# A change to a kernel

A Trainium2 kernel in raw Bass. Each change is traced through the code before it is run; then its result is given, and at the end why.

## The inputs

From the reference program:

~~~python
kernel_name = 'mk_seq_postln_d1_jaxref_r8_e10f01'
~~~

The reference program's inputs, by name, type and shape:

~~~text
L0_attn_x: float32 [8, 512, 128]
L0_attn_Wq: float32 [128, 128]
L0_attn_bq: float32 [128]
L0_attn_Wk: float32 [128, 128]
L0_attn_bk: float32 [128]
L0_attn_Wv: float32 [128, 128]
L0_attn_bv: float32 [128]
L0_attn_Wo: float32 [128, 128]
L0_attn_bo: float32 [128]
L0_attn_phase_modulators: float32 [16, 16]
L0_attn_interference_weights: float32 [16]
L0_ffn_index_b: int32 [256]
L0_ffn_index_t: int32 [256]
L0_ffn_sw1: float32 [64, 128]
L0_ffn_sb1: float32 [64]
L0_ffn_sw2: float32 [64, 128]
L0_ffn_sb2: float32 [64]
L0_ffn_sw3: float32 [128, 64]
L0_ffn_sb3: float32 [128]
L0_ffn_s_ln_g: float32 [64]
L0_ffn_s_ln_b: float32 [64]
L0_ffn_sg_w: float32 [1, 128]
L0_ffn_sg_b: float32 [1]
L0_ffn_eg_w: float32 [8, 128]
L0_ffn_eg_b: float32 [8]
L0_ffn_exp_bias: float32 [8]
L0_ffn_ew1: float32 [8, 64, 128]
L0_ffn_eb1: float32 [8, 64]
L0_ffn_ew2: float32 [8, 64, 128]
L0_ffn_eb2: float32 [8, 64]
L0_ffn_ew3: float32 [8, 128, 64]
L0_ffn_eb3: float32 [8, 128]
L0_ffn_sel_ln_g: float32 [64]
L0_ffn_sel_ln_b: float32 [64]
~~~

## The kernel

This version passes the check below. Parts that the changes do not touch are left out, as marked.

~~~python
from contextlib import ExitStack
import numpy as np
import concourse.bass as bass
from concourse import mybir
ALU = mybir.AluOpType
ACT = mybir.ActivationFunctionType
AX = mybir.AxisListType
F32 = mybir.dt.float32
F32R = mybir.dt.float32r
I32 = mybir.dt.int32
I16 = mybir.dt.int16
BF16 = mybir.dt.bfloat16
P = 128
B, S, E = 8, 512, 128
H, D = 16, 8
W = 16
HID = 64
EXPERTS = 8
M = 256
NB = 4
NG = B // NB
T = S // P
GT = NB * T
NT = B * T
UNITS = NG * H
L = 32
SCALE = float(1.0 / np.sqrt(D))
EPS = 1e-5
MAGIC = float(1.5 * 2 ** 23)
TWO_PI_PARTS = (6.28125, 0.0019350051879882812, 3.019916050561733e-07)
RSQRT_MAGIC = float(0x5f3759df)
NEWTON_STEPS = 3
SLOTS = 3
W_GROUPS = [(0, 3), (3, 3), (6, 3), (9, 3), (12, 3), (15, 1)]
DVE_KT = 2
X_BATCHES = 2
X_COLS = X_BATCHES * S
PIECES = DVE_KT * NB // X_BATCHES
LOG2_E = float(np.log2(np.e))
BIASED_MAGIC = float(1.5 * 2 ** 23 + 127)
LOWEST_Y = -126.0
EXP2 = (1.0000000005541674, 0.6931472057372656, 0.24022646890630472, 0.05550328776967869, 0.009618488957523083,
        0.00133999312182961, 0.00015345811891707452)
PART_LINKS = (0, 4, 7, 9)
PIECE_STEPS = {0: (0, 0), 2: (0, 1), 3: (0, 2), 4: (1, 0), 5: (1, 1), 7: (1, 2), 8: (2, 0), 9: (2, 1), 10: (2, 2),
               11: (3, 0), 12: (3, 1), 13: (3, 2)}
PRODUCT_STEPS = {4: 0, 8: 1, 11: 2, 15: 3}
NWG = len(W_GROUPS)
FIRST_OF = {w0: g for g, (w0, n) in enumerate(W_GROUPS)}
LAST_OF = {w0 + n - 1: g for g, (w0, n) in enumerate(W_GROUPS)}
SLOT_OF = {w: w - w0 for w0, n in W_GROUPS for w in range(w0, w0 + n)}
R_S = 3 * D
R_AUG = R_S + 2
HIGH_BITS = -4096
PREP_LINKS = 6
A = D + 1
VPAD = (SLOTS - 1) * A
LOOP_TILES, LOOP_CHUNKS = 2, GT // 2
TAIL_TILES, TAIL_CHUNKS = 4, GT // 4
HALF = TAIL_CHUNKS // 2
KERR = 2.7e-18 * 1e6
COS_ONE = 2.0 ** -12 / KERR * 0.99
B_LINKS = 5
E_LOADS = 16 * 11
ALL_STORED = 16 * (1 + LOOP_CHUNKS + 2)
MOE_DONE = 7
FF_STEPS = {12: 1, 13: 2, 15: 3, 16: 4, 23: 5, 27: 5.5, 28: 6, 29: 7}
FF_EXP_STEP = 20
def postln_kernel(nc, a):
    with ExitStack() as ctx:
        def sb(name, shape, dt=F32):
            return ctx.enter_context(nc.sbuf_tensor(name, shape, dt))
        def sem(name):
            return ctx.enter_context(nc.semaphore(name))
        x_group = sb("x_group", [P, NB * S])
        comb = sb("comb", [P, NT, E])
        s_t = sb("s_t", [P, 2, T * NB * S])
        x_rows = s_t[:, 1, 0:NT * E].rearrange("p (j e) -> p j e", e=E)
        probs = sb("probs", [P, 2, T * NB * S])
        weighted = sb("weighted", [P, W, GT * D])
        x_next = weighted[:].rearrange("p w n -> p (w n)")
        o_sb = sb("o_sb", [P, 2, S])
        q_t = sb("q_t", [P, S])
        k_t = sb("k_t", [P, S])
        v_t = sb("v_t", [P, S])
        q_s = sb("q_s", [P, S], F32R)
        k_s = sb("k_s", [P, S], F32R)
        low_rows = sb("low_rows", [P, 2, 2])
        m_pad = sb("m_pad", [P, T, P])
        v_pad = sb("v_pad", [P, 2, GT, A + 2 * VPAD])
        r_z = sb("r_z", [P, GT * SLOTS])
        x_y = sb("x_y", [P, X_COLS])
        x_p = sb("x_p", [P, X_COLS])
        x_2k = sb("x_2k", [P, X_COLS], BF16)
        c2_last = sb("c2_last", [P, H])
        high = o_sb
        ident = sb("ident", [P, P])
        w_qkv = sb("w_qkv", [P, 3, E])
        b_qkv = sb("b_qkv", [P, 3, H])
        w_head = sb("w_head", [P, 2, 3, L])
        b_head = sb("b_head", [P, 2, 3])
        c2 = sb("c2", [P, W, H])
        c2_head = sb("c2_head", [P, 2, W])
        iw = sb("iw", [P, W])
        half_pi = sb("half_pi", [P, 1])
        pm = probs[:, 1, 0:4 * W * H].rearrange("p (k n) -> p k n", k=4)
        w_o = sb("w_o", [P, E])
        sw12 = comb[:, NT - 1, :]
# ... lines 109 to 113 left out
        class Chunk:
            WIDTHS = (E, E, E, E, E, HID, HID, 6, 1, 1, 1, 1, 1)
            def __init__(self, k, buffers):
                self.k, self.buffers = k, buffers
                (self.xr, self.xb, self.tt, self.y, self.x1, self.u, self.e,
                 self.stats, self.mean, self.var, self.rstd, self.nt, self.shift) = buffers
                self.h, self.x1b = self.xr, self.y
            def part(self, t0, k):
                return Chunk(k, [b[:, t0:t0 + k, :] for b in self.buffers])
        def new_chunk(k, take):
            return Chunk(k, [take(k * n).rearrange("p (k n) -> p k n", k=k) for n in Chunk.WIDTHS])
        loop_memory = sb("loop_memory", [P, LOOP_TILES * sum(Chunk.WIDTHS)])
        loop_taken = [0]
        def from_loop_memory(n):
            loop_taken[0] += n
            return loop_memory[:, loop_taken[0] - n:loop_taken[0]]
# ... lines 130 to 135 left out
        def scratch(n):
            taken[0] += n
            return flat_s[:, taken[0] - n:taken[0]]
        MT = M // P
        EC = EXPERTS * HID // P
        tail_taken = [0]
        def from_tail_memory(n):
            if tail_taken[0] + n > 2 * T * NB * S:
                return scratch(n)
            tail_taken[0] += n
            return flat_probs[:, tail_taken[0] - n:tail_taken[0]]
# ... lines 147 to 154 left out
        G = 1 + EXPERTS
# ... lines 156 to 180 left out
        psum = ctx.enter_context(nc.psum_tensor("psum", [P, 8, S], F32))
# ... lines 182 to 184 left out
        ff_bank = psum[:, 3, :]
        def products_of(wg):
            return psum[:, 7, :] if wg == NWG - 1 else o_ps[wg % 2]
        names = ("x_loaded x2_loaded sw3_zeroed w_loaded ffw_loaded pm_loaded xg_loaded masks_zeroed b_loaded masks_ready low_step xn_stored m_ready "
# ... lines 189 to 201 left out
        def on_all(ap, n):
            return ap.rearrange("(o n) -> o n", o=1).broadcast_to([P, n])
        def chunk_of(c):
            return tail.part(c * TAIL_TILES, TAIL_TILES), LOOP_CHUNKS + c, GT + c * TAIL_TILES
        def tail_bank(stage, c):
            return psum[:, {1: (0, 1, 2, 3), 2: (4, 5, 6, 7), 3: (0, 1, 2, 3), 4: (4, 5, 6, 7), 6: (0, 1, 2, 3), 7: (7, 0, 1, 2)}[stage][c], :]
        def one_way(eng):
            eng.wait_ge(s["flag_ready"], 1)
            return eng.value_load(flag[0:1, 0:1], min_val=0, max_val=1)
        class Linked:
            def __init__(self, dve, chain, base):
                self.dve, self.chain, self.base, self.n = dve, chain, base, 0
            def __call__(self, ins):
                self.n += 1
                ins.then_inc(self.chain, 1)
                self.dve.wait_ge(self.chain, self.base + self.n)
        C_WAVE = 12
        C_TILE = W * C_WAVE
        C_UNIT = T * C_TILE
# ... lines 221 to 254 left out
        def cos_act(act):
            with act.Fori(0, UNITS) as u:
                for qt in range(T):
                    with act.Fori(0, W) as w:
                        t1 = (u * T + qt) * W + w + 1
                        act.wait_ge(s["c_angle"], t1)
                        nc.scalar.activation(wave[2], wave[1], ACT.Sin, bias=half_pi[:, 0:1], scale=-1.0).then_inc(s["c_cos"], 1)
                        act.wait_ge(s["c_max"], t1)
                        for b in range(NB):
                            last = nc.scalar.activation(wave[3][:, b, :], wave[2][:, b, :], ACT.Exp, bias=cos_small[:, 0, b:b + 1],
                                                        accum_out=cos_small[:, 1, b:b + 1])
                        last.then_inc(s["c_exp"], 1)
        def cos_dve(dve):
            with dve.Fori(0, UNITS) as u:
# ... lines 269 to 275 left out
                for qt in range(T):
# ... lines 277 to 280 left out
                    with dve.Fori(0, W) as w:
# ... lines 282 to 291 left out
                        link(nc.vector.scalar_tensor_tensor(out=wave[1], in0=wave[1], scalar=-1.0, in1=wave[1],
                                                            op0=ALU.mult, op1=ALU.max))
                        nc.vector.tensor_scalar(wave[1], wave[1], float(np.pi), None, ALU.min).then_inc(s["c_angle"], 1)
                        dve.wait_ge(s["c_cos"], t1)
                        link(nc.vector.tensor_tensor(wave[2], wave[2], wave[0], ALU.mult))
                        nc.vector.tensor_reduce(cos_small[:, 0, :], wave[2], AX.X, ALU.max, negate=True).then_inc(s["c_max"], 1)
                        dve.wait_ge(s["c_exp"], t1)
                        link(nc.vector.reciprocal(cos_small[:, 2, :], cos_small[:, 1, :]))
# ... lines 300 to 319 left out
        def _(sp):
            sp.dma_start(x_rows[:, 0:GT, :], x_dram[:, 0:GT, :]).then_inc(s["x_loaded"], 16)
            for i, name in enumerate(("L0_attn_bq", "L0_attn_bk", "L0_attn_bv")):
                sp.dma_start(b_rows[:, i, :], on_all(a[name], E)).then_inc(s["b_loaded"], 16)
            sp.dma_start(x_rows[:, GT:NT, :], x_dram[:, GT:NT, :]).then_inc(s["x2_loaded"], 16)
            for i, name in enumerate(("L0_ffn_index_b", "L0_ffn_index_t")):
                sp.dma_start(index[:, i, :], a[name].rearrange("(j p) -> p j", p=P), allow_slow_non_contiguous=True) \
                    .then_inc(s["i_loaded"], 16)
            sp.wait_ge(s["sw3_zeroed"], 1)
            for dst, name in ((w_o[:], "L0_attn_Wo"), (sw12[0:HID, :], "L0_ffn_sw1"), (sw12[HID:P, :], "L0_ffn_sw2"),
                              (sw3[:, 0, 0, :], "L0_ffn_sw3"), (sw3[:, 1, 1, :], "L0_ffn_sw3")):
                sp.dma_start(dst, a[name]).then_inc(s["ffw_loaded"], 16)
            for i, at, name, n in ((BO, 0, "L0_attn_bo", E), (SB12, 0, "L0_ffn_sb1", HID), (SB12, HID, "L0_ffn_sb2", HID),
                                   (SB3, 0, "L0_ffn_sb3", E), (LN_S, 0, "L0_ffn_s_ln_g", HID), (LN_S, HID, "L0_ffn_s_ln_b", HID),
                                   (LN_X, 0, "L0_ffn_sel_ln_g", HID), (LN_X, HID, "L0_ffn_sel_ln_b", HID)):
                sp.dma_start(rows[:, i, at:at + n], on_all(a[name], n)).then_inc(s["ffw_loaded"], 16)
            sp.wait_ge(s["x_copied"], NT // 4)
            sp.dma_start(a["x_next"], x_next).then_inc(s["xn_stored"], 16)
            sp.wait_ge(s["xn_stored"], 16)
            fast = one_way(sp)
            with sp.If(fast == 1):
                sp.wait_ge(s["proj_done"], H)
                sp.dma_start(x_group[:], a["x_next"]).then_inc(s["xg_loaded"], 16)
            with sp.Else():
                sp.wait_ge(s["c_proj"], H)
                sp.dma_start(x_group[:], a["x_next"]).then_inc(s["xg_loaded"], 16)
            with sp.Fori(0, LOOP_CHUNKS) as k:
                tile = bass.ds(k * LOOP_TILES, LOOP_TILES)
                sp.dma_start(loop_chunk.xr, x_dram[:, tile, :]).then_inc(s["xr_loaded"], 16)
                sp.wait_ge(s["x1_ready"], k + 1)
                sp.dma_start(x1_dram[:, tile, :], loop_chunk.x1).then_inc(s["x1_stored"], 16)
                sp.wait_ge(s["y2_ready"], k + 2)
                sp.dma_start(out_dram[:, tile, :], loop_chunk.y).then_inc(s["out_stored"], 16)
            with sp.If(fast == 1):
                sp.wait_ge(s["proj_done"], UNITS + 1)
                sp.dma_start(x_bo, x_dram[:, GT:NT, :]).then_inc(s["xr_loaded"], 16)
            with sp.Else():
                sp.wait_ge(s["c_proj"], UNITS)
                sp.dma_start(x_bo, x_dram[:, GT:NT, :]).then_inc(s["xr_loaded"], 16)
            sp.wait_ge(s["e_zeroed"], 1)
            for dst, src in ((ew[:, 0, :, :], a["L0_ffn_ew1"].rearrange("(c e) h d -> (e h) c d", c=EC)),
                             (ew[:, 1, :, :], a["L0_ffn_ew2"].rearrange("(c e) h d -> (e h) c d", c=EC)),
                             (ew[:, 2, :, :].rearrange("p c (e h) -> p (c e) h", h=HID), a["L0_ffn_ew3"].rearrange("e d h -> d e h")),
                             (gate_rows[0:1, :], a["L0_ffn_sg_w"]), (gate_rows[1:G, :], a["L0_ffn_eg_w"]),
                             (ew_t[0:EXPERTS, 3 * EC, :], a["L0_ffn_eb3"]),
                             (gate_b[:, 0:1], on_all(a["L0_ffn_sg_b"], 1)), (gate_b[:, 1:G], on_all(a["L0_ffn_eg_b"], EXPERTS)),
                             (gate_b[:, G:G + EXPERTS], on_all(a["L0_ffn_exp_bias"], EXPERTS)),
                             (eb12[:, 0, :], on_all(a["L0_ffn_eb1"].rearrange("e h -> (e h)"), EXPERTS * HID)),
                             (eb12[:, 1, :], on_all(a["L0_ffn_eb2"].rearrange("e h -> (e h)"), EXPERTS * HID))):
                sp.dma_start(dst, src).then_inc(s["e_loaded"], 16)
            for ready, act_ready, dram, src, stored in (("x1_ready", "x1_act", x1_dram, rest.x1, "x1_stored"),
                                                        ("y2_ready", "y2_act", out_dram, rest.y, "out_stored")):
                n = HALF * TAIL_TILES
                sp.wait_ge(s[ready], LOOP_CHUNKS + HALF + (1 if ready == "y2_ready" else 0))
                sp.dma_start(dram[:, GT:GT + n, :], src[:, 0:n, :]).then_inc(s[stored], 16)
                sp.wait_ge(s[act_ready], TAIL_CHUNKS - HALF)
                sp.dma_start(dram[:, GT + n:NT, :], src[:, n:GT, :]).then_inc(s[stored], 16)
            sp.wait_ge(s["x1_stored"], ALL_STORED)
            sp.wait_ge(s["out_stored"], ALL_STORED)
        @block.gpsimd
        def _(pool):
# ... lines 381 to 385 left out
            def stage(n, p, done=s["staged"]):
                h = n % H
                for part in range(3):
                    m = 2 if part else 3
                    nc.gpsimd.tensor_copy(w_head[:, p, 0:m, part * D:(part + 1) * D], w_qkv[:, 0:m, bass.ds(h * D, D)])
                nc.gpsimd.tensor_copy(b_head[:, p, :], b_qkv[:, :, bass.ds(h, 1)])
                nc.gpsimd.tensor_copy(c2_head[:, p, :], c2[:, :, bass.ds(h, 1)]).then_inc(done, 1)
            def add_rows(ch, k, loaded):
                pool.wait_ge(s["xr_loaded"], loaded)
                nc.gpsimd.tensor_tensor(ch.xb, ch.xr, rows[:, BO:BO + 1, :].broadcast_to([P, ch.k, E]), ALU.add) \
                    .then_inc(s["xb_ready"], 1)
            def add_sb3(ch, k, ready=None):
                pool.wait_ge(*(ready or (s["x1_ready"], k + 1)))
                nc.gpsimd.tensor_tensor(ch.x1b, ch.x1, rows[:, SB3:SB3 + 1, :].broadcast_to([P, ch.k, E]), ALU.add) \
                    .then_inc(s["x1b_ready"], 1)
# ... lines 401 to 454 left out
        def _(act):
# ... lines 456 to 460 left out
            act.wait_ge(s["c2_step"], 6)
            nc.scalar.activation(pm[:, 3, :], pm[:, 2, :], ACT.Sin, bias=half_pi[:, 0:1], scale=-1.0).then_inc(s["cos_done"], 1)
            act.preload_act_table(ACT.Exp)
            act.wait_ge(s["x_loaded"], 16)
            act.wait_ge(s["x2_loaded"], 16)
            for j in range(NT):
                last = nc.scalar.activation(x_squares[:, j, :], x_rows[:, j, :], ACT.Square, accum_out=x_sq[:, j:j + 1])
            last.then_inc(s["x_squared"], 1)
            for kt in range(1, T, 2):
                act.wait_ge(s["st_done"], kt + 1)
                nc.scalar.activation(s_t[:, 0, kt * NB * S:(kt + 1) * NB * S], psum[:, 4:8, :].rearrange("p b q -> p (b q)"),
                                     ACT.Copy).then_inc(s["st_shared"], 1)
            act.wait_ge(s["st_shared"], T // 2)
            def exp_of_h(ch, k):
                act.wait_ge(s["ff_dve4"], k + 1)
                nc.scalar.activation(ch.e, ch.h[:, :, 0:HID], ACT.Exp, scale=-1.0).then_inc(s["ff_exp"], 1)
            fast = one_way(act)
            with act.If(fast == 1):
                for g in range(NG):
                    with act.Fori(g * H // 2, (g + 1) * H // 2) as i:
                        for p in range(2):
                            u = i * 2 + p
                            act.wait_ge(s["st_copied"], u * T + T)
                            act.wait_ge(s["staged"], u + 1)
                            for w in range(W):
                                if g == 1 and p * W + w == FF_EXP_STEP:
                                    exp_of_h(loop_chunk, i - H // 2)
                                act.wait_ge(s["pv_done"], u * W + (w + 1))
                                n0 = DVE_KT * NB * S if w == W - 1 else 0
                                nc.scalar.activation(probs[:, w % 2, n0:], s_t[:, p, n0:], ACT.Exp,
                                                     scale=c2_head[:, p, w:w + 1]).then_inc(s["exp_done"], 1)
            with act.Else():
                cos_act(act)
                with act.Fori(0, LOOP_CHUNKS) as k:
                    exp_of_h(loop_chunk, k)
            def copy_tile(stage, c, done, n=TAIL_TILES):
                ch, k, t0 = chunk_of(c)
                act.wait_ge(s[f"ff_pe{stage}"], k + 1)
                nc.scalar.activation(ch.tt[:, 0:n, :].rearrange("p k e -> p (k e)"), tail_bank(stage, c)[:, 0:n * E], ACT.Copy) \
                    .then_inc(s[done], 1)
            def scale_tiles(src, dst, chunks, done):
                for c in chunks:
                    for j in range(c * TAIL_TILES, (c + 1) * TAIL_TILES):
                        last = nc.scalar.activation(dst[:, j, :], src[:, j, :], ACT.Identity, bias=tail.shift[:, j, :],
                                                    scale=tail.rstd[:, j, :])
                    last.then_inc(s[done], 1)
            for c in range(TAIL_CHUNKS):
# ... lines 508 to 518 left out
            act.wait_ge(s["m_dve"], 2)
            nc.scalar.activation(gates, gates, ACT.Exp, scale=-1.0).then_inc(s["m_act"], 1)
            act.wait_ge(s["m_dve"], 3)
            nc.scalar.activation(moe.e, moe.h[:, :, 0:HID], ACT.Exp, scale=-1.0).then_inc(s["m_act"], 1)
            act.wait_ge(s["m_dve"], 4)
            nc.scalar.activation(pair, pair, ACT.Exp).then_inc(s["m_act"], 1)
            act.wait_ge(s["ln_ready"], 2)
            scale_tiles(tail.u, tail.u, range(0, HALF), "u_act")
# ... lines 527 to 530 left out
        def in_parts(link, which, done):
            for i, src, dst in which:
                last = nc.vector.tensor_scalar(high[:, i, :].bitcast(I32), src[:].bitcast(I32), HIGH_BITS, None, ALU.bitwise_and)
            link(last)
            for i, src, dst in which:
                last = nc.vector.tensor_scalar(high[:, i, :], high[:, i, :], low_rows[:, i, 1:2], None, ALU.mult)
            link(last)
            for i, src, dst in which:
                last = nc.vector.scalar_tensor_tensor(out=dst[:], in0=src[:], scalar=low_rows[:, i, 0:1], in1=high[:, i, :],
                                                      op0=ALU.mult, op1=ALU.add)
            last.then_inc(done, 1)
        def piece_dve(dve, piece, part, u, p, h):
            n = u * PIECES + piece
            link = Linked(dve, s["piece_chain"], n * PART_LINKS[3] + PART_LINKS[part])
            a = [c * (-1) ** i for i, c in enumerate(EXP2)]
            def horner(*coefficients):
                for c in coefficients:
                    link(nc.vector.scalar_tensor_tensor(out=x_p[:], in0=x_p[:], scalar=c, in1=x_y[:], op0=ALU.add, op1=ALU.mult))
            if part == 0:
                scores = s_t[:, p, piece * X_COLS:(piece + 1) * X_COLS]
                link(nc.vector.tensor_scalar(x_y[:], scores, c2_last[:, bass.ds(h, 1)], LOWEST_Y, ALU.mult, ALU.max))
                dve.wait_ge(s["piece_used"], n + 1)
                link(nc.vector.tensor_scalar(x_p[:], x_y[:], BIASED_MAGIC, None, ALU.add))
                low_halves = x_p[:].bitcast(I16).rearrange("p (n o) -> p n o", o=2)[:, :, 0:1]
                nc.vector.tensor_scalar(x_2k[:].bitcast(I16).rearrange("p (n o) -> p n o", o=1), low_halves, 7, None,
                                        ALU.logical_shift_left)
                link(nc.vector.scalar_tensor_tensor(out=x_y[:], in0=x_p[:], scalar=BIASED_MAGIC, in1=x_y[:],
                                                    op0=ALU.subtract, op1=ALU.subtract))
                link(nc.vector.tensor_scalar(x_p[:], x_y[:], a[6], None, ALU.mult))
            if part == 1:
                horner(a[5], a[4], a[3])
            if part == 2:
                horner(a[2], a[1])
                nc.vector.scalar_tensor_tensor(out=x_p[:], in0=x_p[:], scalar=a[0], in1=x_2k[:],
                                               op0=ALU.add, op1=ALU.mult).then_inc(s["piece_ready"], 1)
            assert PART_LINKS[part] + link.n == PART_LINKS[part + 1]
        def piece_pe(pe, piece, u, p):
            pe.wait_ge(s["piece_ready"], u * PIECES + (piece + 1))
            if piece == 0:
                pe.wait_ge(s["o_copied"], u * NWG + 2)
            kt, b0 = piece * X_BATCHES // NB, piece * X_BATCHES % NB
            for i in range(X_BATCHES):
                b = b0 + i
                last = nc.tensor.matmul(products_of(NWG - 1)[L * b:L * b + SLOTS * A, :], v_pad[:, p, b * T + kt, VPAD:VPAD + SLOTS * A],
                                        x_p[:, i * S:(i + 1) * S], start=(kt == 0), stop=False)
            last.then_inc(s["piece_used"], 1)
        def prep_pe(pe, step, n, p, group, first=False):
            def banks(j):
                return psum[:, 4:8, :] if first and j % 2 else prep
            if step == 1:
                pe.wait_ge(s["staged"], n + 1)
                if not first:
                    pe.wait_ge(s["st_copied"], n * T)
                if not first:
                    pe.wait_ge(s["xg_loaded"], group * 16 + 16)
                for i in range(3):
                    for b in range(NB):
                        last = nc.tensor.matmul(prep[L * b:L * b + L, i, :], w_head[:, p, i, :],
                                                x_group[:, b * S:(b + 1) * S], start=True, stop=True)
                last.then_inc(s["proj_done"], 1)
            if 2 <= step < 2 + T:
                qt = step - 2
                if qt == 0 or (first and qt == 1):
                    pe.wait_ge(s["qkv_ready"], n + 1)
                else:
                    pe.wait_ge(s["max_done"], n * T + (qt - 1 if first else qt))
                for b in range(NB):
                    last = nc.tensor.matmul(banks(qt)[:, b, :], q_s[L * b:L * b + R_S, qt * P:(qt + 1) * P],
                                            k_s[L * b:L * b + R_S, :], start=True, stop=True)
                last.then_inc(s["scores_done"], 1)
            if step == 2 + T:
                pe.wait_ge(s["m_ready"], n + 1)
                for qt in range(T):
                    nc.tensor.transpose(prep[:, 1, qt * P:(qt + 1) * P], v_t[:, qt * P:(qt + 1) * P], ident[:])
                for qt in range(T):
                    last = nc.tensor.transpose(prep[:, 0, qt * P:(qt + 1) * P], m_pad[:, qt, :], ident[:])
                last.then_inc(s["mrow_done"], 1)
            if 4 + T <= step < 4 + 2 * T:
                kt = step - 4 - T
                if kt == 0 or (first and kt == 1):
                    pe.wait_ge(s["qa_ready"], n + 1)
                elif first:
                    pe.wait_ge(s["st_shared" if kt % 2 else "st_copied"], kt // 2)
                else:
                    pe.wait_ge(s["st_copied"], n * T + kt)
                for b in range(NB):
                    last = nc.tensor.matmul(banks(kt)[:, b, :], k_s[L * b:L * b + R_AUG, kt * P:(kt + 1) * P],
                                            q_s[L * b:L * b + R_AUG, :], start=True, stop=True)
                last.then_inc(s["st_done"], 1)
        def prep_dve(dve, step, n, p, first=False):
            def banks(j):
                return psum[:, 4:8, :] if first and j % 2 else prep
# ... lines 623 to 630 left out
            if 2 <= step < 2 + T:
                qt = step - 2
                dve.wait_ge(s["scores_done"], n * T + (qt + 1))
                nc.vector.tensor_reduce(m_pad[:, qt, :].rearrange("p (b l) -> p b l", l=L)[:, :, R_S:R_S + 1],
                                        banks(qt), AX.X, ALU.max, negate=True).then_inc(s["max_done"], 1)
                if qt == T - 1:
                    dve.wait_ge(s["max_done"], n * T + T)
# ... lines 638 to 647 left out
            if 4 + T <= step < 4 + 2 * T:
                kt = step - 4 - T
                if not (first and kt % 2):
                    dve.wait_ge(s["st_done"], n * T + (kt + 1))
                    nc.vector.tensor_copy(s_t[:, p, kt * NB * S:(kt + 1) * NB * S],
                                          banks(kt).rearrange("p b q -> p (b q)")) \
                        .then_inc(s["st_copied"], 1 + T // 2 if first and kt == T - 2 else 1)
        def tile_of(bank, j, n=E):
            return bank[:, j * E:j * E + n]
# ... lines 657 to 687 left out
        def silu_times(link, ch):
            nc.vector.tensor_tensor(ch.u, ch.h[:, :, 0:HID], ch.h[:, :, HID:E], ALU.mult)
            link(nc.vector.tensor_scalar(ch.e, ch.e, 1.0, None, ALU.add))
            link(nc.vector.reciprocal(ch.e, ch.e))
            link(nc.vector.tensor_tensor(ch.u, ch.u, ch.e, ALU.mult))
        def tile_stats(ch, src):
            for j in range(ch.k):
                last = nc.vector.bn_stats(ch.stats[:, j, :], src[:, j, :])
            return last
# ... lines 697 to 712 left out
        def scaled(ch, src, dst):
            for j in range(ch.k):
                last = nc.vector.tensor_scalar(dst[:, j, :], src[:, j, :], ch.mean[:, j, :], ch.rstd[:, j, :],
                                               ALU.subtract, ALU.mult)
            return last
        def normalised(link, ch, src, n, dst, done=None):
            link(tile_stats(ch, src))
            rstd_of(link, ch, n)
            last = scaled(ch, src, dst)
            if done is not None:
                last.then_inc(done, 1)
            else:
                link(last)
# ... lines 726 to 762 left out
        CHUNK_LINKS = 2 * LINKS_2 + LINKS_5
        STAGES = (1, 2, 3, 4, 5, 5.5, 6, 7)
        def experts_weights_pe(pe):
            pe.wait_ge(s["e_loaded"], E_LOADS)
            for i in range(3):
                for c in range(EC):
                    nc.tensor.transpose(tile_of(psum[:, i, :], c), ew[:, i, c, :], ident[:])
            nc.tensor.transpose(psum[:, 3, 0:G], gate_rows[0:G, :], ident[0:G, 0:G]).then_inc(s["ew_turned"], 1)
# ... lines 771 to 787 left out
        def experts_turn_pe(pe):
            pe.wait_ge(s["m_dve"], 5)
            nc.tensor.transpose(tile_of(psum[:, 6, :], 0), moe.u[:, 0:MT, :].rearrange("p a h -> p (a h)"), ident[:])
            for j in range(MT):
                for c in range(EC):
                    nc.tensor.transpose(tile_of(psum[:, 4 + j, :], c), zx[:, j, c, :], ident[:])
                last = nc.tensor.transpose(tile_of(psum[:, 6, :], 1 + j), zx[:, j, EC, :], ident[:])
            last.then_inc(s["m_pe"], 1)
        def experts_down_pe(pe):
            pe.wait_ge(s["m_dve"], 6)
            for j in range(MT):
                nc.tensor.matmul(tile_of(psum[:, 3, :], j), moe.tt[:, 0, :], sw3_t[:, j, :], start=True, stop=True)
            for j in range(MT):
                for c in range(EC + 1):
                    last = nc.tensor.matmul(tile_of(psum[:, 3, :], MT + j), zx_t[:, j, c, :], ew_t[:, 2 * EC + c, :],
                                            start=(c == 0), stop=(c == EC))
            last.then_inc(s["m_pe"], 1)
        def wide(ap, n):
            return ap.broadcast_to([P, MT, n])
        def two(bank):
            return bank[:, 0:MT * E].rearrange("p (j e) -> p j e", e=E)
        mask = chosen.rearrange("p j (e o) -> p j e o", o=1).broadcast_to([P, MT, EXPERTS, HID])
        def experts_hidden_dve(dve, link):
            def by_expert(ap):
                return ap.rearrange("p j (e h) -> p j e h", h=HID)
# ... lines 813 to 842 left out
            link(nc.vector.tensor_reduce(best, pair, AX.X, ALU.max))
            nc.vector.tensor_tensor(pair, pair, best.broadcast_to([P, MT, 2]), ALU.subtract).then_inc(s["m_dve"], 1)
            dve.wait_ge(s["m_act"], 2)
            silu_times(link, moe)
# ... lines 847 to 861 left out
        def experts_sum_dve(dve, link):
            dve.wait_ge(s["m_pe"], 5)
            link(nc.vector.tensor_tensor(moe.xb[:, 0:MT, :], two(psum[:, 3, :]), wide(rows[:, SB3:SB3 + 1, :], E), ALU.add))
            for j in range(MT):
                last = nc.vector.scalar_tensor_tensor(out=moe.xb[:, j, :], in0=moe.xb[:, j, :], scalar=pair[:, j, 0:1],
                                                      in1=moe.x1[:, j, :], op0=ALU.mult, op1=ALU.add)
            link(last)
            for j in range(MT):
                last = nc.vector.scalar_tensor_tensor(out=moe.xb[:, j, :], in0=tile_of(psum[:, 3, :], MT + j), scalar=pair[:, j, 1:2],
                                                      in1=moe.xb[:, j, :], op0=ALU.mult, op1=ALU.add)
            link(last)
# ... lines 873 to 875 left out
            def src(stage, c):
                return tail_bank(stage, c).rearrange("p (k e) -> p k e", e=E)
            def shifts(ch):
                nc.vector.scalar_tensor_tensor(out=ch.shift, in0=ch.mean, scalar=-1.0, in1=ch.rstd,
                                               op0=ALU.mult, op1=ALU.mult).then_inc(s["ln_ready"], 1)
# ... lines 881 to 938 left out
        def _(pe):
            def turn_x(g):
                pe.wait_ge(s["x_loaded" if g == 0 else "x2_loaded"], 16)
                for q in range(4):
                    n = g * 4 + q
                    if q >= 2:
                        pe.wait_ge(s["x_copied"], n - 1)
                    for j in range(4):
                        last = nc.tensor.transpose(psum[:, 4 + q % 2, j * P:(j + 1) * P], x_rows[:, n * 4 + j, :], ident[:])
                    last.then_inc(s["x_turned"], 1)
# ... lines 949 to 964 left out
            with pe.If(fast == 1):
                for g in range(NG):
                    with pe.Fori(g * H // 2, (g + 1) * H // 2) as i:
                        for p in range(2):
                            u = i * 2 + p
                            def turn_products(wg):
                                n1 = u * NWG + (wg + 1)
                                pe.wait_ge(s["o_copied"], n1 + 2)
                                pe.wait_ge(s["norm_done"], n1)
                                for qt in range(T):
                                    last = nc.tensor.transpose(psum[:, 6, qt * P:(qt + 1) * P],
                                                               o_sb[:, wg % 2, qt * P:(qt + 1) * P], ident[:])
                                last.then_inc(s["ot_done"], 1)
                            for w in range(W):
# ... lines 979 to 981 left out
                                if w in FIRST_OF:
                                    wg = FIRST_OF[w]
                                    pe.wait_ge(s["o_copied"], u * NWG + (wg + 1))
                                c0 = VPAD - A * SLOT_OF[w]
                                for kt in range(DVE_KT if w == W - 1 else 0, T):
# ... lines 987 to 1001 left out
                                if w in FIRST_OF and w > 0:
                                    turn_products(wg - 1)
                            turn_products(NWG - 1)
            with pe.Else():
                cos_pe(pe)
# ... lines 1007 to 1012 left out
            for stage in (1, 2, 3, 4, 6, 7):
# ... lines 1014 to 1017 left out
                    experts_hidden_pe(pe)
                if stage == 7:
                    experts_turn_pe(pe)
                    pe.wait_ge(s["ff_dve6"], LOOP_CHUNKS + TAIL_CHUNKS)
                for c in range(TAIL_CHUNKS):
                    ch, k, t0 = chunk_of(c)
                    ready = {3: (s["x1_act"], c - HALF + 1), 4: (s["tt_act"], c - HALF + 1)}[stage] if stage in (3, 4) and c >= HALF else None
                    ff_pe(pe, stage, ch, k, tail_bank(stage, c), comb[:, t0:t0 + ch.k, :], ready)
            experts_down_pe(pe)
        @block.vector
        def _(dve):
            nc.vector.memset(half_pi[:], float(np.pi / 2))
            nc.vector.memset(comb[:, NT - 3:NT - 1, :], 0.0).then_inc(s["sw3_zeroed"], 1)
            nc.vector.memset(m_pad[:], 0.0).then_inc(s["xg_loaded"], 16)
            nc.vector.memset(ones, 1.0)
            dve.wait_ge(s["pm_loaded"], 32)
            nc.vector.tensor_scalar(iw[:], iw[:], 1.0 / W, None, ALU.mult)
            nc.vector.tensor_scalar(pm[:, 1, :], pm[:, 0, :], float(1 / (2 * np.pi)), MAGIC, ALU.mult, ALU.add).then_inc(s["c2_step"], 1)
            dve.wait_ge(s["c2_step"], 1)
            nc.vector.tensor_scalar(pm[:, 1, :], pm[:, 1, :], MAGIC, None, ALU.subtract).then_inc(s["c2_step"], 1)
            dve.wait_ge(s["c2_step"], 2)
            for i, part in enumerate(TWO_PI_PARTS):
                nc.vector.scalar_tensor_tensor(out=pm[:, 0, :], in0=pm[:, 1, :], scalar=-part, in1=pm[:, 0, :],
                                               op0=ALU.mult, op1=ALU.add).then_inc(s["c2_step"], 1)
                dve.wait_ge(s["c2_step"], 3 + i)
            nc.vector.scalar_tensor_tensor(out=pm[:, 2, :], in0=pm[:, 0, :], scalar=-1.0, in1=pm[:, 0, :],
                                           op0=ALU.mult, op1=ALU.max).then_inc(s["c2_step"], 1)
            dve.wait_ge(s["cos_done"], 1)
            nc.vector.tensor_tensor(c2[:].rearrange("p w h -> p (w h)"), pm[:, 3, :], pm[:, 3, :], ALU.mult).then_inc(s["c2_step"], 1)
            def copy_x(g):
                for q in range(4):
                    dve.wait_ge(s["x_turned"], g * 4 + q + 1)
                    nc.vector.tensor_copy((x_group[:], x_next)[g][:, q * S:(q + 1) * S], psum[:, 4 + q % 2, :]).then_inc(s["x_copied"], 1)
            by_batch = ident[:].rearrange("p (b l) -> p b l", l=L)
            dve.wait_ge(s["masks_ready"], 1)
            link = Linked(dve, s["b_step"], 0)
            for i in range(2):
                nc.vector.tensor_reduce(row_dim[:, i, :], by_batch[:, :, 0:3 * D].rearrange("p b (m d) -> p d b m", d=D), AX.XY, ALU.add)
# ... lines 1056 to 1077 left out
            def bound_of_scores():
                link = Linked(dve, s["bound_chain"], 0)
                link(nc.vector.tensor_tensor(b_sq, b_rows[:, 0:2, :], b_rows[:, 0:2, :], ALU.mult))
                dve.wait_ge(s["r_max"], 1)
                link(nc.vector.scalar_tensor_tensor(out=w_sums, in0=w_sums, scalar=x_sq[:, NT:NT + 1],
                                                    in1=b_sq.rearrange("p i e -> p (i e)"), op0=ALU.mult, op1=ALU.add))
                link(nc.vector.tensor_reduce(by_head, w_sums.rearrange("p (i h d) -> p i h d", i=2, d=D), AX.X, ALU.add))
                link(nc.vector.tensor_tensor(by_head[:, 0, :], by_head[:, 0, :], by_head[:, 1, :], ALU.mult))
                link(nc.vector.tensor_reduce(by_head[:, 1, 0:1], by_head[:, 0, :], AX.X, ALU.max))
                nc.vector.tensor_scalar(flag[:], by_head[:, 1, 0:1], COS_ONE / (4 * SCALE * SCALE), None, ALU.is_le) \
                    .then_inc(s["flag_ready"], 1)
            for step in range(W):
                prep_dve(dve, step, 0, 0, first=True)
                if step == 3:
                    dve.wait_ge(s["x_squared"], 1)
                    nc.vector.tensor_reduce(x_sq[:, NT:NT + 1], x_sq[:, 0:NT], AX.X, ALU.max).then_inc(s["r_ready"], 1)
                if step == 1:
                    nc.vector.memset(v_pad[:], 0.0)
# ... lines 1096 to 1117 left out
            dve.wait_ge(s["c2_step"], 7)
            nc.vector.tensor_scalar(c2_last[:], c2[:, W - 1, :], LOG2_E, None, ALU.mult).then_inc(s["piece_used"], 1)
            dve.wait_ge(s["st_shared"], T // 2)
            dve.wait_ge(s["piece_used"], 1)
            fast = one_way(dve)
            with dve.If(fast == 1):
                for g in range(NG):
                    with dve.Fori(g * H // 2, (g + 1) * H // 2) as i:
                        link = Linked(dve, s["chain"], (i - H // 2) * CHUNK_LINKS)
                        for p in range(2):
                            u = i * 2 + p
                            def weigh(wg):
                                w0, n = W_GROUPS[wg]
                                n1 = u * NWG + (wg + 1)
                                dve.wait_ge(s["ot_done"], n1)
                                ot = ot_ps[:, :, 0:n * A].rearrange("p j (r e) -> p j r e", e=A)
                                rz = r_z[:, 0:GT * n].rearrange("p (j r) -> p j r", r=n)
                                nc.vector.reciprocal(rz, ot[:, :, :, D]).then_inc(s["rz_done"], 1)
                                dve.wait_ge(s["rz_done"], n1 * 2 - 1)
                                nc.vector.tensor_tensor(rz, rz, iw[:, w0:w0 + n].rearrange("p (o r) -> p o r", o=1)
                                                        .broadcast_to([P, GT, n]), ALU.mult).then_inc(s["rz_done"], 1)
                                dve.wait_ge(s["rz_done"], n1 * 2)
                                nc.vector.tensor_tensor(
                                    weighted[:, w0:w0 + n, :].rearrange("p r (j d) -> p j r d", d=D), ot[:, :, :, 0:D],
                                    rz.rearrange("p j (r o) -> p j r o", o=1).broadcast_to([P, GT, n, D]),
                                    ALU.mult).then_inc(s["norm_done"], 1)
                            for w in range(W):
                                if w in PIECE_STEPS:
                                    piece_dve(dve, *PIECE_STEPS[w], u, p, u - g * H)
                                if w in LAST_OF:
                                    wg = LAST_OF[w]
                                    dve.wait_ge(s["pv_done"], u * W + (w + 3))
                                    nc.vector.tensor_copy(o_sb[:, wg % 2, :], products_of(wg)).then_inc(s["o_copied"], 1)
                                prep_dve(dve, w, u + 1, 1 - p)
                                if w in FIRST_OF and w > 0:
                                    weigh(FIRST_OF[w] - 1)
                                m = p * W + w
                                if g == 1 and m in FF_STEPS:
                                    ff_dve(dve, FF_STEPS[m], loop_chunk, i - H // 2, ff_bank, link)
                            weigh(NWG - 1)
                            dve.wait_ge(s["norm_done"], u * NWG + (NWG + 1))
                            nc.vector.tensor_reduce(
                                comb[:, bass.ds(g * GT, GT), bass.ds((u - g * H) * D, D)].rearrange("p (b t) e -> p t b e", b=NB),
                                weighted[:].rearrange("p w (t b d) -> p t b d w", t=T, b=NB), AX.X, ALU.add) \
                                .then_inc(s["comb_done"], 1)
                        if g == 1:
                            assert link.n == CHUNK_LINKS, (link.n, CHUNK_LINKS)
            with dve.Else():
                cos_dve(dve)
                with dve.Fori(0, LOOP_CHUNKS) as k:
                    link = Linked(dve, s["chain"], k * CHUNK_LINKS)
                    for stage in STAGES:
                        ff_dve(dve, stage, loop_chunk, k, ff_bank, link)
            tail_dve(dve)
_INS = ['L0_attn_x', 'L0_attn_Wq', 'L0_attn_bq', 'L0_attn_Wk', 'L0_attn_bk', 'L0_attn_Wv', 'L0_attn_bv', 'L0_attn_Wo',
        'L0_attn_bo', 'L0_attn_phase_modulators', 'L0_attn_interference_weights', 'L0_ffn_index_b', 'L0_ffn_index_t',
        'L0_ffn_sw1', 'L0_ffn_sb1', 'L0_ffn_sw2', 'L0_ffn_sb2', 'L0_ffn_sw3', 'L0_ffn_sb3', 'L0_ffn_s_ln_g',
        'L0_ffn_s_ln_b', 'L0_ffn_sg_w', 'L0_ffn_sg_b', 'L0_ffn_eg_w', 'L0_ffn_eg_b', 'L0_ffn_exp_bias', 'L0_ffn_ew1',
        'L0_ffn_eb1', 'L0_ffn_ew2', 'L0_ffn_eb2', 'L0_ffn_ew3', 'L0_ffn_eb3', 'L0_ffn_sel_ln_g', 'L0_ffn_sel_ln_b']
_OUT = (8, 512, 128)
def kernel(**inputs):
    import numpy as _np
    import concourse.bacc as _bacc
    from concourse import mybir as _mybir
    from concourse.bass_utils import run_bass_kernel_spmd as _run
    nc = _bacc.Bacc("TRN2", target_bir_lowering=False, num_devices=1)
    arrays, args = {}, {}
    for name in _INS:
        x = _np.ascontiguousarray(inputs[name])
        arrays[f"in_{name}_dram"] = x
        args[name] = nc.dram_tensor(f"in_{name}_dram", x.shape, _mybir.dt.from_np(x.dtype), kind="ExternalInput").ap()
    args["x1"] = nc.dram_tensor("x1_dram", (4096, 128), _mybir.dt.float32, kind="Internal").ap()
    args["x_next"] = nc.dram_tensor("x_next_dram", (128, 2048), _mybir.dt.float32, kind="Internal").ap()
    args["out"] = nc.dram_tensor("out_0_dram", _OUT, _mybir.dt.float32, kind="ExternalOutput").ap()
    postln_kernel(nc, args)
    r = _run(nc, [arrays], core_ids=[0])
    return r.results[0]["out_0_dram"]
~~~

## The check

Each version is built for the chip and then run in the instruction-level simulator with its race detector on. The run must end, and the outputs must be finite and agree with the reference within bounds. A version can fail by a data race, a semaphore race, a deadlock, NaN or inf, wrong values, a read of memory that it has not written, or a refusal by the build. The simulator fills memory that was never written with NaN and refuses most reads of bytes that still belong to an earlier tile.

## Change 1, to the kernel above

~~~diff
--- before.py
+++ after.py
@@ -32,19 +32,20 @@
 NEWTON_STEPS = 3
 SLOTS = 3
 W_GROUPS = [(0, 3), (3, 3), (6, 3), (9, 3), (12, 3), (15, 1)]
-DVE_KT = 2
-X_BATCHES = 2
-X_COLS = X_BATCHES * S
-PIECES = DVE_KT * NB // X_BATCHES
+DVE_KT = 3
+X_COLS = NB * S
+PIECES = DVE_KT
 LOG2_E = float(np.log2(np.e))
-BIASED_MAGIC = float(1.5 * 2 ** 23 + 127)
 LOWEST_Y = -126.0
-EXP2 = (1.0000000005541674, 0.6931472057372656, 0.24022646890630472, 0.05550328776967869, 0.009618488957523083,
-        0.00133999312182961, 0.00015345811891707452)
-PART_LINKS = (0, 4, 7, 9)
-PIECE_STEPS = {0: (0, 0), 2: (0, 1), 3: (0, 2), 4: (1, 0), 5: (1, 1), 7: (1, 2), 8: (2, 0), 9: (2, 1), 10: (2, 2),
-               11: (3, 0), 12: (3, 1), 13: (3, 2)}
-PRODUCT_STEPS = {4: 0, 8: 1, 11: 2, 15: 3}
+EXP2 = (1.0000000720243355, 0.6931469729420637, 0.24022120187733026, 0.05550713283174646, 0.009675540932398906,
+        0.0013276471959171143)
+LN_K = float(np.float32(-np.log(EXP2[5])))
+K_EXP2 = tuple(c * float(np.exp(LN_K)) for c in EXP2[:5])
+PART_LINKS = (0, 2, 3, 4, 5, 6)
+PIECE_STEPS = {0: (0, 0, 2), 2: (0, 2, 3), 3: (0, 3, 4), 4: (0, 4, 5),
+               5: (1, 0, 1), 7: (1, 1, 3), 8: (1, 3, 4), 10: (1, 4, 5),
+               11: (2, 0, 1), 12: (2, 1, 3), 13: (2, 3, 5)}
+PRODUCT_STEPS = {6: 0, 12: 1, 15: 2}
 NWG = len(W_GROUPS)
 FIRST_OF = {w0: g for g, (w0, n) in enumerate(W_GROUPS)}
 LAST_OF = {w0 + n - 1: g for g, (w0, n) in enumerate(W_GROUPS)}
@@ -92,6 +93,8 @@
         x_y = sb("x_y", [P, X_COLS])
         x_p = sb("x_p", [P, X_COLS])
         x_2k = sb("x_2k", [P, X_COLS], BF16)
+        x_n = x_2k[:].bitcast(I16)
+        ln_k = sb("ln_k", [P, 1])
         c2_last = sb("c2_last", [P, H])
         high = o_sb
         ident = sb("ident", [P, P])
@@ -486,8 +489,8 @@
                                 if g == 1 and p * W + w == FF_EXP_STEP:
                                     exp_of_h(loop_chunk, i - H // 2)
                                 act.wait_ge(s["pv_done"], u * W + (w + 1))
-                                n0 = DVE_KT * NB * S if w == W - 1 else 0
-                                nc.scalar.activation(probs[:, w % 2, n0:], s_t[:, p, n0:], ACT.Exp,
+                                n0, bias = (DVE_KT * NB * S, ln_k[:, 0:1]) if w == W - 1 else (0, 0.0)
+                                nc.scalar.activation(probs[:, w % 2, n0:], s_t[:, p, n0:], ACT.Exp, bias=bias,
                                                      scale=c2_head[:, p, w:w + 1]).then_inc(s["exp_done"], 1)
             with act.Else():
                 cos_act(act)
@@ -541,38 +544,35 @@
             last.then_inc(done, 1)
         def piece_dve(dve, piece, part, u, p, h):
             n = u * PIECES + piece
-            link = Linked(dve, s["piece_chain"], n * PART_LINKS[3] + PART_LINKS[part])
-            a = [c * (-1) ** i for i, c in enumerate(EXP2)]
-            def horner(*coefficients):
-                for c in coefficients:
-                    link(nc.vector.scalar_tensor_tensor(out=x_p[:], in0=x_p[:], scalar=c, in1=x_y[:], op0=ALU.add, op1=ALU.mult))
+            link = Linked(dve, s["piece_chain"], n * PART_LINKS[5] + PART_LINKS[part])
+            scores = s_t[:, p, piece * X_COLS:(piece + 1) * X_COLS]
+            scale = c2_last[:, bass.ds(h, 1)]
+            def horner(c):
+                link(nc.vector.scalar_tensor_tensor(out=x_p[:], in0=x_p[:], scalar=c, in1=x_y[:], op0=ALU.add, op1=ALU.mult))
             if part == 0:
-                scores = s_t[:, p, piece * X_COLS:(piece + 1) * X_COLS]
-                link(nc.vector.tensor_scalar(x_y[:], scores, c2_last[:, bass.ds(h, 1)], LOWEST_Y, ALU.mult, ALU.max))
+                dve.wait_ge(s["piece_ready"], n + 1)
+                link(nc.vector.tensor_scalar(x_n, scores, scale, LOWEST_Y, ALU.mult, ALU.max))
+                link(nc.vector.scalar_tensor_tensor(out=x_y[:], in0=scores, scalar=scale, in1=x_n, op0=ALU.mult, op1=ALU.subtract))
+            if part == 1:
+                nc.vector.tensor_scalar(x_n, x_n, 127.0, 128.0, ALU.add, ALU.mult)
                 dve.wait_ge(s["piece_used"], n + 1)
-                link(nc.vector.tensor_scalar(x_p[:], x_y[:], BIASED_MAGIC, None, ALU.add))
-                low_halves = x_p[:].bitcast(I16).rearrange("p (n o) -> p n o", o=2)[:, :, 0:1]
-                nc.vector.tensor_scalar(x_2k[:].bitcast(I16).rearrange("p (n o) -> p n o", o=1), low_halves, 7, None,
-                                        ALU.logical_shift_left)
-                link(nc.vector.scalar_tensor_tensor(out=x_y[:], in0=x_p[:], scalar=BIASED_MAGIC, in1=x_y[:],
-                                                    op0=ALU.subtract, op1=ALU.subtract))
-                link(nc.vector.tensor_scalar(x_p[:], x_y[:], a[6], None, ALU.mult))
-            if part == 1:
-                horner(a[5], a[4], a[3])
+                link(nc.vector.scalar_tensor_tensor(out=x_p[:], in0=x_y[:], scalar=K_EXP2[4], in1=x_y[:], op0=ALU.add, op1=ALU.mult))
             if part == 2:
-                horner(a[2], a[1])
-                nc.vector.scalar_tensor_tensor(out=x_p[:], in0=x_p[:], scalar=a[0], in1=x_2k[:],
+                horner(K_EXP2[3])
+            if part == 3:
+                horner(K_EXP2[2])
+            if part == 4:
+                horner(K_EXP2[1])
+                nc.vector.scalar_tensor_tensor(out=x_p[:], in0=x_p[:], scalar=K_EXP2[0], in1=x_2k[:],
                                                op0=ALU.add, op1=ALU.mult).then_inc(s["piece_ready"], 1)
             assert PART_LINKS[part] + link.n == PART_LINKS[part + 1]
         def piece_pe(pe, piece, u, p):
-            pe.wait_ge(s["piece_ready"], u * PIECES + (piece + 1))
+            pe.wait_ge(s["piece_ready"], u * PIECES + (piece + 2))
             if piece == 0:
                 pe.wait_ge(s["o_copied"], u * NWG + 2)
-            kt, b0 = piece * X_BATCHES // NB, piece * X_BATCHES % NB
-            for i in range(X_BATCHES):
-                b = b0 + i
-                last = nc.tensor.matmul(products_of(NWG - 1)[L * b:L * b + SLOTS * A, :], v_pad[:, p, b * T + kt, VPAD:VPAD + SLOTS * A],
-                                        x_p[:, i * S:(i + 1) * S], start=(kt == 0), stop=False)
+            for b in range(NB):
+                last = nc.tensor.matmul(products_of(NWG - 1)[L * b:L * b + SLOTS * A, :], v_pad[:, p, b * T + piece, VPAD:VPAD + SLOTS * A],
+                                        x_p[:, b * S:(b + 1) * S], start=(piece == 0), stop=False)
             last.then_inc(s["piece_used"], 1)
         def prep_pe(pe, step, n, p, group, first=False):
             def banks(j):
@@ -1027,6 +1027,7 @@
         @block.vector
         def _(dve):
             nc.vector.memset(half_pi[:], float(np.pi / 2))
+            nc.vector.memset(ln_k[:], LN_K).then_inc(s["piece_ready"], 1)
             nc.vector.memset(comb[:, NT - 3:NT - 1, :], 0.0).then_inc(s["sw3_zeroed"], 1)
             nc.vector.memset(m_pad[:], 0.0).then_inc(s["xg_loaded"], 16)
             nc.vector.memset(ones, 1.0)
@@ -1143,7 +1144,9 @@
                                     ALU.mult).then_inc(s["norm_done"], 1)
                             for w in range(W):
                                 if w in PIECE_STEPS:
-                                    piece_dve(dve, *PIECE_STEPS[w], u, p, u - g * H)
+                                    piece, part0, part1 = PIECE_STEPS[w]
+                                    for part in range(part0, part1):
+                                        piece_dve(dve, piece, part, u, p, u - g * H)
                                 if w in LAST_OF:
                                     wg = LAST_OF[w]
                                     dve.wait_ge(s["pv_done"], u * W + (w + 3))
@@ -1180,7 +1183,7 @@
     import concourse.bacc as _bacc
     from concourse import mybir as _mybir
     from concourse.bass_utils import run_bass_kernel_spmd as _run
-    nc = _bacc.Bacc("TRN2", target_bir_lowering=False, num_devices=1)
+    nc = _bacc.Bacc("TRN2", target_bir_lowering=False, num_devices=1, dynamic_dma_scratch_size=4096)
     arrays, args = {}, {}
     for name in _INS:
         x = _np.ascontiguousarray(inputs[name])
~~~

### Trace

1. The diff in order.
 - Constants: `DVE_KT` 2→3, `X_COLS` 1024→2048, `PIECES` 4→3, a degree-5 `EXP2`, new `LN_K`/`K_EXP2`, five parts in `PART_LINKS`, new `PIECE_STEPS` and `PRODUCT_STEPS`.
 - Buffers: x_y, x_p and x_2k double; `x_n` is an int16 view of x_2k; new `ln_k` [P,1].
 - ACT: at w = 15 `n0` becomes 6144 and the bias becomes `ln_k`.
 - `piece_dve` is rewritten, using piece_ready, piece_used and piece_chain.
 - `piece_pe`: wait `+2`, four matmuls, `start=(piece == 0)`, bank 7.
 - DVE start: memset of `ln_k` increments piece_ready.
 - The DVE loop runs a range of parts.
 - `Bacc` gets `dynamic_dma_scratch_size=4096`.

2. Space. x_y and x_p grow 4096 B each and x_2k grows 2048 B: 10240 B per partition, plus 4 B for `ln_k` before any padding. The Trainium skill's SBUF page gives the SWDGE descriptor carveout as 16 KiB per partition. If the new argument sets that to 4096 B, 12288 B come free, which exceeds the growth by about 2 KiB. The full total cannot be formed with declarations left out. Whether any Pool-queue DMA in the omitted lines needs a larger ring cannot be read here; the printed x, weight-row and output traffic is issued from `sp`, which has no SBUF ring.

3. Algebra. `exp(LN_K)` is 1/c5, so `K_EXP2[i]` = c_i/c5. Part 1 gives (y+K4)y. Part 2 adds K3 and multiplies by y, part 3 uses K2, part 4 K1, and the last op adds K0 and multiplies by 2^n. That is y^5+K4y^4+K3y^3+K2y^2+K1y+K0, the `EXP2` series divided by c5, a factor near 753. Does the ACT share match? It computes exp(scale·s + LN_K), the same factor. All of wave 15 (kt 0–2 on DVE, kt 3 on ACT) is scaled alike, and `nc.vector.reciprocal(rz, ot[:, :, :, D])` divides by the column sum, so the factor cancels.

4. The exponent. `tensor_scalar(x_n, scores, scale, LOWEST_Y, mult, max)` stores n as int16. Scores have the row maximum subtracted through the augmented rows, so n runs from −126 to about 0. Then (n+127)·128 is 128 at n = −126 and 16256 at n = 0, the bf16 bits of 2^-126 and 1.0, with no int16 overflow. Are the dtypes legal? The Trainium skill's VectorE page says compute is fp32 with integer operands converted, exact below 2^24, so int16 streams beside fp32 are ordinary. The skill does not say how fp32 rounds to int16. To nearest gives |y| ≤ 0.5. Truncation would give y in (−1, 0], where the series still errs only about 1e-4, in one of 16 waves.

5. Below the clamp: `x_y` is no longer clamped. For y = −200, n = −126 and the remainder is −74; the monic polynomial is around −2e9 and is multiplied by 2^-126. That is negligible beside a row sum near 753, and finite.

6. Chain counts. Part 0 has 2 links, parts 1 to 4 have 1 each: 2, 3, 4, 5, 6, matching `PART_LINKS`, so the assert holds. Bases are 6n: 0 for the first piece, 288 at n = 48, 570 at n = 95. `PIECE_STEPS` covers parts 0–5 of pieces 0, 1 and 2 in order, without gap or repeat.

7. piece_ready. The memset brings it to 1. Piece n waits n+1, hence n finished pieces: at n = 0 the memset, at n = 1 piece 0, at n = 95 value 96. That orders the new write of x_n after the previous final read of x_2k. PE waits `u * PIECES + (piece + 2)`: 2 for the first piece, 97 for the last, which is piece n finished. All increments come from DVE in its order, so no stray increment satisfies a wait.

8. piece_used. `c2_last` provides 1 and PE adds one per piece. Part 1 waits n+1 immediately before writing x_p, so piece n−1 has been consumed. Part 0 writes only x_n and x_y, which PE never reads. Moving the wait into part 1 is therefore safe as far as PE is concerned.

9. Is the unlinked `tensor_scalar(x_n, x_n, 127.0, 128.0, ...)` a hazard? Its input was last written by linked part 0, and the read by the subtract is linked too. Its output is next read in part 4, after four linked later DVE instructions. The Trainium skill's tensor-engine page calls DVE strict FIFO, and its VectorE page says one intervening DVE op already removes a stale same-engine read. In place, source and destination coincide element by element. This holds.

10. `ln_k` on ACT: nobody on ACT waits for piece_ready. But the memset precedes DVE's c2_step and flag_ready increments; ACT waits `c2_step` 6 and, through `one_way(act)`, flag_ready, before the loop. The same path carries `half_pi`. Other waves pass immediate 0.0, the identity bias.

11. Scores for kt 2. For u = 0 DVE's own copy at step 10 wrote them; the later DVE increment and wait on piece_used 1 follow it. For later u, step 10 of the preceding unit wrote them, with many linked waits in between. kt 1's first version came from ACT and is covered by `st_shared`. The next unit's copies go to `s_t[:, 1-p]`, not the half being read.

12. Bank 7. Piece 0 waits o_copied `u * NWG + 2`; `turn_products` waits n1+2, so two starting credits are implied and every previous unit's copy is done. Each b writes 27 rows of its own 32-row quadrant, so `start` at piece 0 clears each quadrant once; pieces 1 and 2 accumulate. PE's ACT share is `range(3, 4)`, kt 3, columns 6144:8192, exactly what ACT writes. The start and stop flags there are left out.

13. Can the new schedule lock? Piece 0 ends at DVE step 4 and PE uses it at 6; DVE step 7 part 1 needs that. Piece 1 ends at DVE 10, PE 12; DVE step 12 part 1 needs that. Piece 2 ends at 13, PE 15; the next unit's step 0 needs that. PE step 6's prep wait on m_ready follows the maxima at DVE step 5, as far as printed. At PE step 12 the FIRST_OF wait needs copies through group 2 (DVE 8); `turn_products(3)` needs the copy at DVE 11 and weigh(2) at DVE 9. No printed PE wait up to step 12 reaches DVE 12. At m = 12 and 28 feed-forward stages 1 and 6 sit on DVE's same step, after its piece. PE's feed-forward placement is in the omitted lines 987–1001, so a PE feed-forward wait ahead of the step-12 product would be the one way to a cycle; the printed lines show none.

14. Weighing: arithmetic, counts, buffer reuse and bank use all close. The riskiest new access is part 0's write of x_n over x_2k, closed by `dve.wait_ge(s["piece_ready"], n + 1)`. The residue is the omitted PE step order and the smaller DMA scratch, neither showing a fault. The forecast is a pass.

Verdict before the run: it passes the check (chance of passing: 83 in 100).

### Result

The version passed the check. It also gave the right result on a Trainium2 chip.

## Why change 1 passed

A near version failed with a data race:

~~~text
RaceCondition: Single-core race (core 0)
WRITE(x_2k) without proper synchronization with prior op READ(x_2k) which is DVE instruction #108, but this WRITE is only synchronized with DVE instructions through #107.
Prior Instruction I-3604 : DVE TensorScalarPtr wait:S[piece_chain]>=R[DVE_tmp_3601] out=[dt.float32@x_p_set:[[2048, 128], [1, 2048]]] in=[dt.float32@x_p_set:[[2048, 128], [1, 2048]], 753.2120575741293, dt.bfloat16@x_2k_set:[[2048, 128], [1, 2048]]] op0=AluOpType.add reverse0=False op1=AluOpType.mult reverse1=False apply_transpose=False is_tensor_scalar_addr=False is_scalar_tensor_tensor=True is_tensor_tensor_scan=False negate_second_output=False  update:S[piece_ready]++1
[cut]
~~~

From that version to this one:

~~~diff
--- before.py
+++ after.py
@@ -551,4 +551,5 @@
                 link(nc.vector.scalar_tensor_tensor(out=x_p[:], in0=x_p[:], scalar=c, in1=x_y[:], op0=ALU.add, op1=ALU.mult))
             if part == 0:
+                dve.wait_ge(s["piece_ready"], n + 1)
                 link(nc.vector.tensor_scalar(x_n, scores, scale, LOWEST_Y, ALU.mult, ALU.max))
                 link(nc.vector.scalar_tensor_tensor(out=x_y[:], in0=scores, scalar=scale, in1=x_n, op0=ALU.mult, op1=ALU.subtract))
@@ -567,5 +568,5 @@
             assert PART_LINKS[part] + link.n == PART_LINKS[part + 1]
         def piece_pe(pe, piece, u, p):
-            pe.wait_ge(s["piece_ready"], u * PIECES + (piece + 1))
+            pe.wait_ge(s["piece_ready"], u * PIECES + (piece + 2))
             if piece == 0:
                 pe.wait_ge(s["o_copied"], u * NWG + 2)
@@ -1027,5 +1028,5 @@
         def _(dve):
             nc.vector.memset(half_pi[:], float(np.pi / 2))
-            nc.vector.memset(ln_k[:], LN_K)
+            nc.vector.memset(ln_k[:], LN_K).then_inc(s["piece_ready"], 1)
             nc.vector.memset(comb[:, NT - 3:NT - 1, :], 0.0).then_inc(s["sw3_zeroed"], 1)
             nc.vector.memset(m_pad[:], 0.0).then_inc(s["xg_loaded"], 16)
~~~

The delicate place is the reuse of x_2k. The last op of a piece, in part 4, reads `x_2k[:]`, increments piece_ready and is not linked. The next piece's part 0 writes the same bytes as `x_n`. The old kernel wrote x_2k after `dve.wait_ge(s["piece_used"], n + 1)`, and PE raises piece_used only after waiting on piece_ready, so the read was ordered. Change 1 moves that wait into part 1, after the first write of x_n.

The near version has no piece_ready wait in part 0. Its message names the pair's buffer and its earlier op: WRITE(x_2k) against READ(x_2k) by DVE #108, synchronised only through #107. I-3604, scalar 753.21, is the part 4 op with `K_EXP2[0]`. The write is the part 0 `tensor_scalar(x_n, ...)`; the message does not print it, so this is likely.

The passing version waits `dve.wait_ge(s["piece_ready"], n + 1)`. The `ln_k` memset supplies the first 1, so piece n waits for n finished pieces: 1 at the start, 96 at n = 95. PE's `+ 2` absorbs that credit, so it still waits for piece n itself, 97 at the end. The deciding rule comes from the message: being earlier in DVE's program does not order an unwaited read before a later write. Whether the near version fails on a chip: not run.

The trace in hindsight. The forecast was right. Step 7 decided it: it counted piece_ready from the memset's 1 through 96 and PE's 97, and tied the wait to "the previous final read of x_2k", the very pair in the near version's message.

One step holds a false phrase. Step 6 says "covers parts 0–5 of pieces 0, 1 and 2"; there are five parts, 0 to 4, and 5 is only the exclusive end of the range. Its link counts and bases are right.

Step 13 rested on the left-out PE feed-forward placement, and step 2 on a total that cannot be formed. The pass settles the tested build: it fits and does not lock. Step 4 left the int16 rounding open; the values pass, but the rounding mode stays unshown.

To carry over. When a wait that also guarded a scratch buffer is moved later in a piece, check which write now precedes it and whether the last unlinked read of that buffer is waited for. If a starting credit is added to that semaphore, recount every other waiter.
